# Moving the near-path one-hot construction from VectorE to ScalarE in tile pairs, with weight staging aliased onto the output buffer and the VectorE and GpSimd steps reordered

A Trainium2 kernel in raw Bass, reviewed for correctness before it was run.

## The reference

~~~python
import numpy as np
import jax
import jax.numpy as jnp
def _softmax(x, axis=-1):
    return jax.nn.softmax(x, axis=axis)
def _gelu(x):
    return jax.nn.gelu(x, approximate=True)
def _silu(x):
    return jax.nn.silu(x)
def _sigmoid(x):
    return jax.nn.sigmoid(x)
def _layernorm(x, axis=-1, eps=1e-05):
    m = jnp.mean(x, axis=axis, keepdims=True)
    v = jnp.var(x, axis=axis, keepdims=True)
    return (x - m) / jnp.sqrt(v + eps)
def _scatter_add(tgt, idx, src, axis=0):
    return tgt.at[idx].add(src)
def _segment_sum(src, seg, n):
    return jax.ops.segment_sum(src, seg, n)
kernel_name = 'mk_xattn_seq_d1_seqx_r4_2f63df'
def setup_inputs(seed: int=0):
    np.random.seed(seed)
    _w = jnp.asarray
    def _rec_inputs():
        import jax
        import jax.numpy as jnp
        _rk = jax.random.key(seed)
        x = -0.0003929 + 0.9999 * jax.random.normal(jax.random.fold_in(_rk, 1), (8, 512, 256), jnp.float32)
        _lenS = 512 - jax.random.randint(jax.random.fold_in(_rk, 7), (8,), 0, max(1, 512 // 4) + 1, jnp.int32)
        _lenS2 = 512 - jax.random.randint(jax.random.fold_in(_rk, 8), (8,), 0, max(1, 512 // 4) + 1, jnp.int32)
        _ctx_1024P = jax.random.normal(jax.random.fold_in(_rk, 11), (8, 16, 256), jnp.float32)
        _ctx_1024c = jax.random.dirichlet(jax.random.fold_in(_rk, 511), 0.3 * jnp.ones((16,), jnp.float32), (8, 512))
        _ctx_1024t = jnp.einsum('bsk,bkd->bsd', _ctx_1024c, _ctx_1024P)
        _ctx_1024t = _ctx_1024t * jax.lax.rsqrt(jnp.mean(jnp.square(_ctx_1024t)) + 1e-12) * 0.953939
        ctx_1024 = 0.000227908 + 0.99994 * (_ctx_1024t + 0.3 * jax.random.normal(jax.random.fold_in(_rk, 611), (8, 512, 256), jnp.float32))
        itok_BxS_0_255 = jax.random.randint(jax.random.fold_in(_rk, 12), (8, 512), 0, 64, jnp.int32)
        return (x, ctx_1024, itok_BxS_0_255)
    x, ctx_1024, itok_BxS_0_255 = _rec_inputs()
    def _L0_xattn_setup():
        import jax, jax.numpy as jnp
        import numpy as np
        import math
        EPS_RMS = 1.1920929e-07
        EPS_DEN = 1e-06
        def rmsnorm(x, gamma):
            ms = jnp.mean(x * x, axis=-1, keepdims=True)
            return x * jax.lax.rsqrt(ms + EPS_RMS) * gamma
        key = jax.random.key(seed)
        ks = jax.random.split(key, 8)
        B, T, K, D = (4, 1024, 64, 256)
        x_tokens = jax.random.normal(ks[0], (B, T, D), dtype=jnp.float32)
        ctx = jax.random.normal(ks[1], (B, K, D), dtype=jnp.float32)
        idx = jnp.sort(jax.random.randint(ks[2], (B, T), 0, K), axis=-1)
        s = 1.0 / math.sqrt(D)
        Wq = jax.random.normal(ks[3], (D, D), dtype=jnp.float32) * s
        Wk = jax.random.normal(ks[4], (D, D), dtype=jnp.float32) * s
        Wv = jax.random.normal(ks[5], (D, D), dtype=jnp.float32) * s
        Wo = jax.random.normal(ks[6], (D, D), dtype=jnp.float32) * s
        return {'x_tokens': x_tokens, 'ctx': ctx, 'ctx_index_per_token': idx, 'gamma_q': jnp.ones((D,), jnp.float32), 'gamma_kv': jnp.ones((D,), jnp.float32), 'Wq': Wq, 'Wk': Wk, 'Wv': Wv, 'Wo': Wo}
    _L0_xattn_all = _L0_xattn_setup()
    _L0_xattn_in = {k: v for k, v in _L0_xattn_all.items() if k in ('gamma_q', 'gamma_kv', 'Wq', 'Wk', 'Wv', 'Wo')}
    del _L0_xattn_all
    return {'x': x, 'ctx_1024': ctx_1024, 'itok_BxS_0_255': itok_BxS_0_255, 'L0_xattn_gamma_q': _L0_xattn_in['gamma_q'], 'L0_xattn_gamma_kv': _L0_xattn_in['gamma_kv'], 'L0_xattn_Wq': _L0_xattn_in['Wq'], 'L0_xattn_Wk': _L0_xattn_in['Wk'], 'L0_xattn_Wv': _L0_xattn_in['Wv'], 'L0_xattn_Wo': _L0_xattn_in['Wo']}
def reference(x, ctx_1024, itok_BxS_0_255, L0_xattn_gamma_q, L0_xattn_gamma_kv, L0_xattn_Wq, L0_xattn_Wk, L0_xattn_Wv, L0_xattn_Wo):
    import jax
    import jax.numpy as jnp
    def _L0_xattn_ref(x_tokens, ctx, ctx_index_per_token, gamma_q, gamma_kv, Wq, Wk, Wv, Wo):
        import jax, jax.numpy as jnp
        import numpy as np
        import math
        EPS_RMS = 1.1920929e-07
        EPS_DEN = 1e-06
        def rmsnorm(x, gamma):
            ms = jnp.mean(x * x, axis=-1, keepdims=True)
            return x * jax.lax.rsqrt(ms + EPS_RMS) * gamma
        B, T, D = x_tokens.shape
        K = ctx.shape[1]
        H = 16
        hd = D // H
        def split(x):
            return x.reshape(B, -1, H, hd).transpose(0, 2, 1, 3)
        q = split(rmsnorm(x_tokens, gamma_q) @ Wq.T)
        kn = rmsnorm(ctx, gamma_kv)
        k = split(kn @ Wk.T)
        v = split(kn @ Wv.T)
        ctx_pos = jnp.arange(K)[None, None, :]
        mask = (jnp.abs(ctx_pos - ctx_index_per_token[:, :, None]) <= 1)[:, None]
        scores = jnp.einsum('bhqd,bhkd->bhqk', q, k) / math.sqrt(hd)
        w = jnp.square(jax.nn.relu(scores))
        w = jnp.where(mask, w, 0.0)
        denom = jnp.maximum(w.sum(-1, keepdims=True), EPS_DEN)
        out = jnp.einsum('bhqk,bhkd->bhqd', w / denom, v)
        out = out.transpose(0, 2, 1, 3).reshape(B, T, D)
        return x_tokens + out @ Wo.T
    x = _L0_xattn_ref(x, ctx_1024, itok_BxS_0_255, L0_xattn_gamma_q, L0_xattn_gamma_kv, L0_xattn_Wq, L0_xattn_Wk, L0_xattn_Wv, L0_xattn_Wo)
    return x
_drawn_inputs = setup_inputs
def setup_inputs(seed=0):
    import zlib
    import numpy as np
    out = dict(_drawn_inputs(seed))
    spreads = {'L0_xattn_gamma_q': (1.0, 0.2), 'L0_xattn_gamma_kv': (1.0, 0.2)}
    factors = {}
    for name, (base, spread) in spreads.items():
        noise = np.random.default_rng([zlib.crc32(name.encode()), seed]).standard_normal(out[name].shape)
        drawn = base * np.exp(spread * noise) if base else spread * noise
        out[name] = jnp.asarray(drawn.astype(out[name].dtype))
    for name, factor in factors.items():
        out[name] = (out[name] * factor).astype(out[name].dtype)
    return out
~~~

## The kernel before

This version passed the check below.

~~~python
from contextlib import ExitStack
import concourse.bass as bass
from concourse import mybir
F32 = mybir.dt.float32
F32R = mybir.dt.float32r
I32 = mybir.dt.int32
ALU = mybir.AluOpType
ACT = mybir.ActivationFunctionType
AX = mybir.AxisListType
B, S, D, H = 8, 512, 256, 16
HD = D // H
P = 128
KC = D // P
TPB = S // P
NT = B * TPB
WIN = 3
BLK = 64
ROWS = BLK + WIN - 1
NBLK = S // BLK + 2
EPS_RMS = 1.1920929e-07
EPS_DEN = 1e-06
SQ_SCALE = (HD * EPS_DEN / D) ** 0.5
DEN_LEAST = HD * EPS_DEN * EPS_RMS
AHEAD = 2
LAG = TPB
WARM = 10
PARTS = ((0, 0), (1, 0), (0, 1))
class Path:
    def __init__(self, blocks, ahead):
        self.blocks = blocks
        self.ahead = ahead
    def units(self, b):
        if self.ahead:
            return [(b, b)]
        return [(b * len(self.blocks) + c, c) for c in range(len(self.blocks))]
NEAR = Path([0], True)
ANY = Path(list(range(-1, NBLK - 1)), False)
def is_first(n):
    return isinstance(n, int) and n == 0
def is_last(b):
    return isinstance(b, int) and b == B - 1
def makes_table(path, b):
    return path.ahead and not (isinstance(b, int) and b + AHEAD >= B)
def first_tile(b, i):
    return is_first(b) and i == 0
def wait_all(eng, *waits):
    for _, n in waits:
        if not isinstance(n, int):
            eng.compute_val(n)
    for sem, n in waits:
        eng.wait_ge(sem, n)
def over_batches(eng, body, alone=1):
    for b in range(alone):
        body(b)
    with eng.Fori(alone, B - AHEAD) as b:
        body(b)
    for b in range(B - AHEAD, B):
        body(b)
def window_attention(nc, x_rows, x_cols, ctx_rows, ctx_cols, idx_cols, idx_all, gammas, wq, wkv, wo, out):
    with ExitStack() as stack:
        def sb(name, shape, dt=F32):
            return stack.enter_context(nc.sbuf_tensor(name, shape, dt))
        def pb(name, shape):
            return stack.enter_context(nc.psum_tensor(name, shape, F32))
        def sem(name):
            return stack.enter_context(nc.semaphore(name))
        wkv_raw = sb("wkv_raw", [P, KC, 2 * D])
        wo_raw = sb("wo_raw", [P, KC, D])
        wq_hl = sb("wq_hl", [P, 2, KC, D], F32R)
        wkv_hl = sb("wkv_hl", [P, 2, KC, 2 * D], F32R)
        wo_hl = sb("wo_hl", [P, 2, KC, D], F32R)
        gamma_sb = sb("gamma_sb", [P, 2, KC])
        gq_sb = gamma_sb[:, 0, :]
        gkv_sb = gamma_sb[:, 1, :]
        ident = sb("ident", [P, P])
        ones = sb("ones", [P, P])
        idx_sb = sb("idx_sb", [P, NT], I32)
        idx_max = sb("idx_max", [P, 1])
        idx_min = sb("idx_min", [P, 1])
        above = sb("above", [P, 1])
        outside = sb("outside", [P, 1])
        path_flag = sb("path_flag", [1, 1], I32)
        x_sb = sb("x_sb", [P, NT, D])
        xT = sb("xT", [P, TPB, KC, P])
        xT_hl = sb("xT_hl", [P, TPB, 2, KC, P], F32R)
        idx_bc = sb("idx_bc", [P, B, S], I32)
        row_i32 = sb("row_i32", [P, 1], I32)
        row_and = sb("row_and", [P, 1], I32)
        row_of = sb("row_of", [P, 1])
        onehot = sb("onehot", [P, NBLK, P], F32R)
        cT = sb("cT", [P, NBLK, KC * ROWS])
        cT_hl = sb("cT_hl", [P, 2, KC, ROWS], F32R)
        c_rows = sb("c_rows", [ROWS, NBLK, D])
        c_sq = sb("c_sq", [ROWS, D])
        c_ss = sb("c_ss", [ROWS, NBLK])
        c_var = sb("c_var", [ROWS, NBLK])
        c_root = sb("c_root", [ROWS, NBLK])
        c_r0 = sb("c_r0", [ROWS, NBLK])
        c_r0sq = sb("c_r0sq", [ROWS, NBLK])
        c_vr = sb("c_vr", [ROWS, NBLK])
        c_fix = sb("c_fix", [ROWS, NBLK])
        c_rms = sb("c_rms", [ROWS, NBLK])
        kv_hi = sb("kv_hi", [ROWS, 2 * D], F32R)
        kv_lo = sb("kv_lo", [ROWS, 2 * D], F32R)
        table = sb("table", [P, max(B, NBLK), WIN, 2 * D], F32R)
        x_sq = sb("x_sq", [P, D])
        x_ss = sb("x_ss", [P, TPB])
        q_sb = sb("q_sb", [P, 2, D])
        prod = sb("prod", [P, 2, WIN * D])
        score = sb("score", [P, TPB, WIN * H])
        w_raw = sb("w_raw", [P, 2, WIN * H])
        den = sb("den", [P, 2, H])
        den_max = sb("den_max", [P, 2, H])
        den_inv = sb("den_inv", [P, 2, H])
        w_sb = sb("w_sb", [P, TPB, WIN * H])
        v_sb = sb("v_sb", [P, TPB, WIN * D])
        wq_raw = v_sb[:, TPB - 1, 0:KC * D].rearrange("p (k n) -> p k n", k=KC)
        wv = sb("wv", [P, 2, WIN * D])
        aT_hl = sb("aT_hl", [P, 2, 2, KC, P], F32R)
        o_sb = sb("o_sb", [P, TPB, D])
        k_ps = pb("k_ps", [P, 2, 512])
        v_ps = pb("v_ps", [P, 2, 512])
        q_ps = pb("q_ps", [P, 512])
        a_ps = pb("a_ps", [P, 512])
        o_ps = pb("o_ps", [P, 512])
        kv_ps = pb("kv_ps", [P, 512])
        k_win = k_ps[:, :, :].rearrange("p a b -> p (a b)")
        v_win = v_ps[:, :, :].rearrange("p a b -> p (a b)")
        idx_here = sem("idx_here")
        wkv_here = sem("wkv_here")
        wq_here = sem("wq_here")
        wo_here = sem("wo_here")
        wkv_high = sem("wkv_high")
        wkv_split = sem("wkv_split")
        wq_high = sem("wq_high")
        wq_split = sem("wq_split")
        wo_high = sem("wo_high")
        wo_split = sem("wo_split")
        ones_ready = sem("ones_ready")
        ident_ready = sem("ident_ready")
        outside_step = sem("outside_step")
        outside_summed = sem("outside_summed")
        flag_ready = sem("flag_ready")
        row_step = sem("row_step")
        xT_loaded = [sem(f"xT_loaded{i}") for i in range(0, TPB, 2)]
        xT_high = sem("xT_high")
        xT_split = sem("xT_split")
        x_loaded = sem("x_loaded")
        idx_loaded = sem("idx_loaded")
        ctx_loaded = sem("ctx_loaded")
        ctx_squared = sem("ctx_squared")
        ctx_var = sem("ctx_var")
        ctx_root = sem("ctx_root")
        rms_step = sem("rms_step")
        ctx_rms = sem("ctx_rms")
        cT_high = sem("cT_high")
        cT_split = sem("cT_split")
        kv_ready = sem("kv_ready")
        hi_ready = sem("hi_ready")
        lo_ready = sem("lo_ready")
        table_loaded = sem("table_loaded")
        onehot_ready = sem("onehot_ready")
        x_squared = sem("x_squared")
        q_ready = sem("q_ready")
        q_copied = sem("q_copied")
        k_ready = sem("k_ready")
        v_ready = sem("v_ready")
        v_copied = sem("v_copied")
        prod_ready = sem("prod_ready")
        score_ready = sem("score_ready")
        squared_ready = sem("squared_ready")
        den_step = sem("den_step")
        w_ready = sem("w_ready")
        wv_ready = sem("wv_ready")
        wv_here = sem("wv_here")
        aT_ready = sem("aT_ready")
        aT_high = sem("aT_high")
        aT_split = sem("aT_split")
        o_ready = sem("o_ready")
        o_copied = sem("o_copied")
        res_ready = sem("res_ready")
        end_ready = sem("end_ready")
        stored = sem("stored")
        def weigh(engine, i):
            return engine.tensor_tensor(
                wv[:, i % 2, :].rearrange("p (a d) -> p a d", d=HD), v_sb[:, i, :].rearrange("p (a d) -> p a d", d=HD),
                w_sb[:, i, :].unsqueeze(2).to_broadcast([P, WIN * H, HD]), ALU.mult)
        def a_bank(t):
            return (a_ps, q_ps)[t % 2]
        def o_bank(t):
            return (o_ps, kv_ps)[t % 2]
        block = stack.enter_context(nc.Block())
        def either(eng, run):
            eng.wait_ge(flag_ready, 1)
            flag = eng.value_load(path_flag[0:1, 0:1], min_val=0, max_val=P)
            with eng.If(flag == 0):
                run(NEAR)
            with eng.Else():
                run(ANY)
        @block.sync
        def _(sp):
            def load_columns(b, i):
                sp.dma_start(xT[:, i:i + 2, :, :], x_cols[b, i // 2]).then_inc(xT_loaded[i // 2], 16)
            def load_tokens(b):
                if not is_first(b):
                    sp.wait_ge(x_loaded, b * 16)
                    sp.wait_ge(idx_loaded, b * 16)
                sp.dma_start(idx_bc[:, b, :], idx_cols[b].partition_broadcast(P)).then_inc(idx_loaded, 16)
                sp.dma_start(x_sb[:, :, :].rearrange("p (b i) d -> p b i d", i=TPB)[:, b, :, :],
                             x_rows[b]).then_inc(x_loaded, 16)
            sp.dma_start(idx_sb[:, :], idx_all).then_inc(idx_here, 16)
            sp.dma_start(gamma_sb[:, :, :], gammas).then_inc(wkv_here, 16)
            sp.dma_start(wkv_raw[:, :, :], wkv).then_inc(wkv_here, 16)
            sp.dma_start(cT[:, 0:1, :], ctx_cols[0:1, 1].rearrange("b p k r -> p b (k r)")).then_inc(ctx_loaded, 16)
            sp.dma_start(c_rows[:, 0:1, :], ctx_rows[0:1, 1].rearrange("b r d -> r b d")).then_inc(ctx_loaded, 16)
            sp.dma_start(wq_raw[:, :, :], wq).then_inc(wq_here, 16)
            load_columns(0, 0)
            load_tokens(0)
            sp.wait_ge(ctx_loaded, 32)
            sp.dma_start(cT[:, 1:B, :], ctx_cols[1:B, 1].rearrange("b p k r -> p b (k r)")).then_inc(ctx_loaded, 16)
            sp.dma_start(c_rows[:, 1:B, :], ctx_rows[1:B, 1].rearrange("b r d -> r b d")).then_inc(ctx_loaded, 16)
            load_columns(0, 2)
            sp.dma_start(wo_raw[:, :, :], wo).then_inc(wo_here, 16)
            def load_context(b):
                if not is_first(b):
                    sp.wait_ge(cT_split, b * NBLK)
                sp.wait_ge(ctx_loaded, (b + 2) * 32)
                sp.wait_ge(ctx_squared, b * NBLK) if not is_first(b) else None
                sp.dma_start(c_rows[:, :, :], ctx_rows[b].rearrange("c r d -> r c d")).then_inc(ctx_loaded, 16)
                sp.dma_start(cT[:, :, :], ctx_cols[b].rearrange("c p k r -> p c (k r)")).then_inc(ctx_loaded, 16)
            def place_table(u, slot, tiles=None):
                if tiles is None:
                    sp.wait_ge(hi_ready, u + 1)
                else:
                    wait_all(sp, (v_ready, tiles), (hi_ready, u + 1))
                dst = table[:, slot, :, :]
                for j in range(WIN):
                    sp.dma_start(dst[0:BLK, j, :].bitcast(F32), kv_hi[j:j + BLK, :].bitcast(F32)).then_inc(table_loaded, 16)
                sp.wait_ge(lo_ready, u + 1)
                for j in range(WIN):
                    sp.dma_start(dst[BLK:P, j, :].bitcast(F32), kv_lo[j:j + BLK, :].bitcast(F32)).then_inc(table_loaded, 16)
            def store(b, i):
                if is_last(b):
                    sp.wait_ge(end_ready, i + 2)
                else:
                    sp.wait_ge(res_ready, TPB * b + i + 2)
                rows = x_sb[:, :, :].rearrange("p (b i) d -> p b i d", i=TPB)
                sp.dma_start(out[b][:, i:i + 2, :], rows[:, b, i:i + 2, :]).then_inc(stored, 16)
            def run(path):
                if path.ahead:
                    place_table(0, 0)
                def body(b):
                    if not path.ahead:
                        load_context(b)
                        for u, slot in path.units(b):
                            place_table(u, slot, TPB * b if slot == 0 and not is_first(b) else None)
                    if path.ahead and not (is_first(b) or is_last(b)):
                        place_table(b + 1, b + 1)
                    for i in range(0, TPB, 2):
                        if not is_last(b):
                            sp.wait_ge(xT_split, TPB * b + i + 2)
                            load_columns(b + 1, i)
                        if i == 0 and not is_last(b):
                            load_tokens(b + 1)
                        if path.ahead and first_tile(b, i):
                            place_table(1, 1)
                    if not (isinstance(b, int) and b < 2):
                        store(b - 2, 0)
                        store(b - 2, 2)
                over_batches(sp, body, alone=2)
                for b in range(B - 2, B):
                    store(b, 0)
                    store(b, 2)
                sp.wait_ge(stored, 16 * 2 * B)
            either(sp, run)
        @block.gpsimd
        def _(pool):
            nc.gpsimd.memset(ones[:, :], 1.0).then_inc(ones_ready, 1)
            nc.gpsimd.iota(row_i32[:, :], pattern=[[0, 1]], base=0, channel_multiplier=1).then_inc(row_step, 1)
            pool.wait_ge(ones_ready, 1)
            nc.gpsimd.affine_select(out=ident[:, :], in_=ones[:, :], compare_op=ALU.is_equal, fill=0.0, base=0,
                                    pattern=[[-1, P]], channel_multiplier=1).then_inc(ident_ready, 1)
            def split_columns(t, i):
                pool.wait_ge(xT_high, t + 1)
                nc.gpsimd.tensor_tensor(xT_hl[:, i, 1, :, :], xT[:, i, :, :], xT_hl[:, i, 0, :, :].bitcast(F32),
                                        ALU.subtract).then_inc(xT_split, 1)
            def residual(t, i):
                pool.wait_ge(o_copied, t + 1)
                nc.gpsimd.tensor_tensor(x_sb[:, t, :], o_sb[:, i % TPB, :], x_sb[:, t, :], ALU.add).then_inc(res_ready, 1)
            def run(path):
                split_columns(0, 0)
                split_columns(1, 1)
                pool.wait_ge(wo_here, 16)
                nc.gpsimd.tensor_copy(wo_hl[:, 0, :, :], wo_raw[:, :, :]).then_inc(wo_high, 1)
                pool.wait_ge(wo_high, 1)
                nc.gpsimd.tensor_tensor(wo_hl[:, 1, :, :], wo_raw[:, :, :], wo_hl[:, 0, :, :].bitcast(F32),
                                        ALU.subtract).then_inc(wo_split, 1)
                for i in range(2, TPB):
                    split_columns(i, i)
                def body(b):
                    for i in range(TPB):
                        t = TPB * b + i
                        if not is_last(b):
                            split_columns(t + TPB, i)
                        if is_last(b) and i == 2:
                            residual(t - 3, (i + 1) % TPB)
                            continue
                        pool.wait_ge(w_ready, 2 * b + i // 2 + 1)
                        pool.wait_ge(v_copied, t + 1)
                        if not is_first(b) or i >= 2:
                            pool.wait_ge(aT_ready, t - 1)
                        weigh(nc.gpsimd, i).then_inc(wv_ready, 1)
                        if not (is_first(b) and i < 3) and not (is_last(b) and i == 3):
                            residual(t - 3, (i + 1) % TPB)
                over_batches(pool, body)
            either(pool, run)
        @block.scalar
        def _(act):
            act.wait_ge(ones_ready, 1)
            nc.scalar.activation(c_root[0:1, 0:1], ones[0:1, 0:1], ACT.Sqrt)
            def ctx_square(u, slot, loads):
                act.wait_ge(ctx_loaded, loads)
                if not is_first(u):
                    act.wait_ge(ctx_squared, u)
                nc.scalar.activation(c_sq[:, :], c_rows[:, slot, :], ACT.Square,
                                     accum_out=c_ss[:, :].unsqueeze(2)[:, slot, :]).then_inc(ctx_squared, 1)
            def ctx_sqrt(g, slots):
                act.wait_ge(ctx_var, g + 1)
                nc.scalar.activation(c_root[:, slots], c_var[:, slots], ACT.Sqrt).then_inc(ctx_root, 1)
            def ctx_high(u, slot):
                if isinstance(u, int) and u < 2:
                    act.wait_ge(ctx_loaded, 32 * (u + 1))
                if not is_first(u):
                    act.wait_ge(kv_ready, u)
                nc.scalar.activation(cT_hl[:, 0, :, :].rearrange("p k r -> p (k r)"), cT[:, slot, :],
                                     ACT.Copy).then_inc(cT_high, 1)
            def kv_high(g, u, slot):
                act.wait_ge(kv_ready, u + 1)
                act.wait_ge(ctx_rms, g + 1)
                if not is_first(u):
                    act.wait_ge(table_loaded, u * 32 * WIN)
                nc.scalar.activation(kv_hi[:, :], kv_ps[0:ROWS, :], ACT.Copy,
                                     scale=c_rms[:, :].unsqueeze(2)[:, slot, :]).then_inc(hi_ready, 1)
            def columns_high(t, i, loads):
                act.wait_ge(xT_loaded[i // 2], loads)
                nc.scalar.activation(xT_hl[:, i, 0, :, :], xT[:, i, :, :], ACT.Copy).then_inc(xT_high, 1)
            def attention_high(t, i, bank=a_ps):
                act.wait_ge(aT_ready, t + 1)
                nc.scalar.activation(aT_hl[:, i % 2, 0, :, :].rearrange("p k t -> p (k t)"), bank[:, 0:D],
                                     ACT.Copy).then_inc(aT_high, 1)
            def copy_out(t, i):
                act.wait_ge(o_ready, t + 1)
                nc.scalar.activation(o_sb[:, i % TPB, :], o_ps[:, 0:D], ACT.Copy).then_inc(o_copied, 1)
            def run(path):
                act.wait_ge(wkv_here, 32)
                for k in range(KC):
                    nc.scalar.activation(wkv_hl[:, 0, k, :], wkv_raw[:, k, :], ACT.Copy,
                                         scale=gkv_sb[:, k:k + 1]).then_inc(wkv_high, 1)
                    if path.ahead and k == 0:
                        ctx_square(0, 0, 32)
                if path.ahead:
                    ctx_high(0, 0)
                    ctx_sqrt(0, slice(0, 1))
                act.wait_ge(wq_here, 16)
                for k in range(KC):
                    last = nc.scalar.activation(wq_hl[:, 0, k, :], wq_raw[:, k, :], ACT.Copy, scale=gq_sb[:, k:k + 1])
                last.then_inc(wq_high, 1)
                columns_high(0, 0, 16)
                columns_high(1, 1, 16)
                if path.ahead:
                    kv_high(0, 0, 0)
                if path.ahead:
                    ctx_high(1, 1)
                    for u in range(1, B):
                        ctx_square(u, u, 64)
                    ctx_sqrt(1, slice(1, B))
                def body(b):
                    if not path.ahead:
                        for u, slot in path.units(b):
                            ctx_square(u, slot, 32 * (b + 3))
                        ctx_sqrt(b, slice(0, NBLK))
                        for u, slot in path.units(b):
                            ctx_high(u, slot)
                            kv_high(b, u, slot)
                    for i in range(TPB):
                        t = TPB * b + i
                        if not is_first(b):
                            attention_high(t - LAG, i)
                        if makes_table(path, b) and i == 0:
                            ctx_high(b + AHEAD, b + AHEAD)
                        act.wait_ge(q_ready, t + 1)
                        if not is_first(b) or i >= 2:
                            act.wait_ge(prod_ready, t - 1)
                        nc.scalar.activation(q_sb[:, i % 2, :], q_ps[:, 0:D], ACT.Copy).then_inc(q_copied, 1)
                        if i < 2:
                            if not is_first(b):
                                act.wait_ge(q_ready, t - 1)
                            columns_high(t + 2, i + 2, 16 * (b + 1))
                        elif not is_last(b):
                            act.wait_ge(q_ready, t - 1)
                            columns_high(t + 2, i - 2, 16 * (b + 2))
                        if path.ahead and first_tile(b, i):
                            kv_high(1, 1, 1)
                        if makes_table(path, b) and i == 3:
                            kv_high(1, b + AHEAD, b + AHEAD)
                        act.wait_ge(v_ready, t + 1)
                        if not is_first(b):
                            act.wait_ge(wv_ready, t - TPB + 1)
                        nc.scalar.activation(v_sb[:, i, :], v_win[:, 0:WIN * D], ACT.Copy).then_inc(v_copied, 1)
                        if i == 0:
                            act.wait_ge(x_loaded, 16 * (b + 1))
                        if not first_tile(b, i):
                            act.wait_ge(x_squared, t)
                        if not is_first(b):
                            act.wait_ge(w_ready, 2 * b + i // 2 - 1)
                        nc.scalar.activation(x_sq[:, :], x_sb[:, t, :], ACT.Square, scale=SQ_SCALE,
                                             accum_out=x_ss[:, i:i + 1]).then_inc(x_squared, 1)
                        if not is_first(b):
                            copy_out(t - LAG, i)
                over_batches(act, body)
                for t in range(NT - LAG, NT):
                    attention_high(t, t, a_bank(t))
            either(act, run)
        @block.vector
        def _(dve):
            dve.wait_ge(idx_here, 16)
            nc.vector.tensor_reduce(idx_max[:, :], idx_sb[:, :], AX.X, ALU.max)
            nc.vector.tensor_reduce(idx_min[:, :], idx_sb[:, :], AX.X, ALU.min).then_inc(outside_step, 1)
            dve.wait_ge(outside_step, 1)
            nc.vector.tensor_scalar(above[:, :], idx_max[:, :], float(BLK - 1), None, ALU.is_gt).then_inc(outside_step, 1)
            dve.wait_ge(outside_step, 2)
            nc.vector.scalar_tensor_tensor(outside[:, :], idx_min[:, :], 0.0, above[:, :], ALU.is_lt,
                                           ALU.max).then_inc(outside_step, 1)
            dve.wait_ge(row_step, 1)
            nc.vector.tensor_scalar(row_and[:, :], row_i32[:, :], BLK - 1, None, ALU.bitwise_and).then_inc(row_step, 1)
            dve.wait_ge(row_step, 2)
            nc.vector.tensor_copy(row_of[:, :], row_and[:, :]).then_inc(row_step, 1)
            dve.wait_ge(outside_summed, 1)
            nc.vector.tensor_copy(path_flag[0:1, 0:1], q_ps[0:1, 0:1]).then_inc(flag_ready, 1)
            dve.wait_ge(row_step, 3)
            def ctx_variance(g, slots, n):
                dve.wait_ge(ctx_squared, n)
                if not is_first(g):
                    dve.wait_ge(ctx_rms, g)
                nc.vector.tensor_scalar(c_var[:, slots], c_ss[:, slots], 1.0 / D, EPS_RMS, ALU.mult, ALU.add).then_inc(ctx_var, 1)
            def ctx_norms(g, slots):
                dve.wait_ge(ctx_root, g + 1)
                nc.vector.reciprocal(c_r0[:, slots], c_root[:, slots]).then_inc(rms_step, 1)
                dve.wait_ge(rms_step, 4 * g + 1)
                nc.vector.tensor_tensor(c_r0sq[:, slots], c_r0[:, slots], c_r0[:, slots], ALU.mult).then_inc(rms_step, 1)
                dve.wait_ge(rms_step, 4 * g + 2)
                nc.vector.tensor_tensor(c_vr[:, slots], c_r0sq[:, slots], c_var[:, slots], ALU.mult).then_inc(rms_step, 1)
                dve.wait_ge(rms_step, 4 * g + 3)
                nc.vector.tensor_scalar(c_fix[:, slots], c_vr[:, slots], -0.5, 1.5, ALU.mult, ALU.add).then_inc(rms_step, 1)
                dve.wait_ge(rms_step, 4 * g + 4)
                nc.vector.tensor_tensor(c_rms[:, slots], c_r0[:, slots], c_fix[:, slots], ALU.mult).then_inc(ctx_rms, 1)
            def ctx_low(u, slot):
                dve.wait_ge(cT_high, u + 1)
                nc.vector.tensor_tensor(cT_hl[:, 1, :, :].rearrange("p k r -> p (k r)"), cT[:, slot, :],
                                        cT_hl[:, 0, :, :].rearrange("p k r -> p (k r)").bitcast(F32),
                                        ALU.subtract).then_inc(cT_split, 1)
            def kv_low(u, slot):
                dve.wait_ge(hi_ready, u + 1)
                nc.vector.scalar_tensor_tensor(kv_lo[:, :], kv_ps[0:ROWS, :], c_rms[:, :].unsqueeze(2)[:, slot, :],
                                               kv_hi[:, :].bitcast(F32), ALU.mult, ALU.subtract).then_inc(lo_ready, 1)
            idx_tiles = idx_bc[:, :, :].rearrange("p b (i t) -> p (b i) t", t=P)
            def make_onehot(path, t, i):
                for c, blk in enumerate(path.blocks):
                    last = nc.vector.tensor_scalar(onehot[:, i if path.ahead else c, :], idx_tiles[:, t, :],
                                                   float(BLK * blk), row_of[:, :], ALU.subtract, ALU.is_equal)
                last.then_inc(onehot_ready, 1)
            def onehot_ahead(path, b, i):
                t = TPB * b + i
                if not path.ahead:
                    if not first_tile(b, i):
                        dve.wait_ge(v_ready, t)
                    make_onehot(path, t, i)
                elif not (is_last(b) and i >= 2):
                    if i == 2:
                        dve.wait_ge(idx_loaded, 16 * (b + 2))
                    if not is_first(b) or i >= 2:
                        dve.wait_ge(v_ready, t - 1)
                    make_onehot(path, t + 2, (i + 2) % TPB)
            def attention_low(t, i, bank=a_ps):
                dve.wait_ge(aT_high, t + 1)
                nc.vector.tensor_tensor(aT_hl[:, i % 2, 1, :, :].rearrange("p k t -> p (k t)"), bank[:, 0:D],
                                        aT_hl[:, i % 2, 0, :, :].rearrange("p k t -> p (k t)").bitcast(F32),
                                        ALU.subtract).then_inc(aT_split, 1)
            def residual(t):
                dve.wait_ge(o_ready, t + 1)
                nc.vector.tensor_tensor(x_sb[:, t, :], o_bank(t)[:, 0:D], x_sb[:, t, :], ALU.add).then_inc(end_ready, 1)
            def weights(b, i):
                pair = 2 * b + i // 2 - 1
                t = TPB * b + i
                at = (i - 2) % TPB
                both = slice(at, at + 2)
                def square():
                    dve.wait_ge(score_ready, t)
                    nc.vector.scalar_tensor_tensor(w_raw[:, :, :], score[:, both, :], 0.0, score[:, both, :],
                                                   ALU.max, ALU.mult).then_inc(squared_ready, 1)
                def sums():
                    dve.wait_ge(squared_ready, pair + 1)
                    nc.vector.tensor_reduce(den[:, :, :], w_raw[:, :, :].rearrange("p t (j h) -> p t h j", j=WIN),
                                            AX.X, ALU.add).then_inc(den_step, 1)
                def bound():
                    dve.wait_ge(den_step, 3 * pair + 1)
                    dve.wait_ge(x_squared, t)
                    nc.vector.scalar_tensor_tensor(den_max[:, :, :], x_ss[:, both].unsqueeze(2).to_broadcast([P, 2, H]),
                                                   DEN_LEAST, den[:, :, :], ALU.add, ALU.max).then_inc(den_step, 1)
                def invert():
                    dve.wait_ge(den_step, 3 * pair + 2)
                    nc.vector.reciprocal(den_inv[:, :, :], den_max[:, :, :]).then_inc(den_step, 1)
                def normalize():
                    dve.wait_ge(den_step, 3 * pair + 3)
                    nc.vector.tensor_tensor(
                        w_sb[:, both, :].rearrange("p t (j h) -> p t j h", j=WIN),
                        w_raw[:, :, :].rearrange("p t (j h) -> p t j h", j=WIN),
                        den_inv[:, :, :].unsqueeze(2).to_broadcast([P, 2, WIN, H]), ALU.mult).then_inc(w_ready, 1)
                return square, sums, bound, invert, normalize
            def run(path):
                for k in range(KC):
                    dve.wait_ge(wkv_high, k + 1)
                    nc.vector.scalar_tensor_tensor(wkv_hl[:, 1, k, :], wkv_raw[:, k, :], gkv_sb[:, k:k + 1],
                                                   wkv_hl[:, 0, k, :].bitcast(F32), ALU.mult,
                                                   ALU.subtract).then_inc(wkv_split, 1)
                    if path.ahead and k == 0:
                        ctx_variance(0, slice(0, 1), 1)
                if path.ahead:
                    ctx_low(0, 0)
                    ctx_norms(0, slice(0, 1))
                dve.wait_ge(wq_high, 1)
                for k in range(KC):
                    last = nc.vector.scalar_tensor_tensor(wq_hl[:, 1, k, :], wq_raw[:, k, :], gq_sb[:, k:k + 1],
                                                          wq_hl[:, 0, k, :].bitcast(F32), ALU.mult, ALU.subtract)
                last.then_inc(wq_split, 1)
                if path.ahead:
                    kv_low(0, 0)
                    ctx_low(1, 1)
                    dve.wait_ge(idx_loaded, 16)
                    make_onehot(path, 0, 0)
                    make_onehot(path, 1, 1)
                    ctx_variance(1, slice(1, B), B)
                    ctx_norms(1, slice(1, B))
                def body(b):
                    if not path.ahead:
                        ctx_variance(b, slice(0, NBLK), NBLK * (b + 1))
                        ctx_norms(b, slice(0, NBLK))
                        for u, slot in path.units(b):
                            ctx_low(u, slot)
                            kv_low(u, slot)
                        dve.wait_ge(idx_loaded, 16 * (b + 1))
                    for i in range(TPB):
                        t = TPB * b + i
                        steps = [lambda: None] * 5
                        if i % 2 == 0 and (not is_first(b) or i > 0):
                            steps = weights(b, i)
                        if not is_first(b):
                            attention_low(t - LAG, i)
                        steps[0]()
                        if makes_table(path, b) and i == 0:
                            ctx_low(b + AHEAD, b + AHEAD)
                        if i % 2 == 0 or not path.ahead:
                            onehot_ahead(path, b, i)
                        for step in steps[1:4]:
                            step()
                        dve.wait_ge(q_copied, t + 1)
                        dve.wait_ge(k_ready, t + 1)
                        nc.vector.tensor_tensor(
                            prod[:, i % 2, :].rearrange("p (j d) -> p j d", j=WIN),
                            k_win[:, 0:WIN * D].rearrange("p (j d) -> p j d", j=WIN),
                            q_sb[:, i % 2, :].unsqueeze(1).to_broadcast([P, WIN, D]), ALU.mult).then_inc(prod_ready, 1)
                        steps[4]()
                        if i % 2 == 1 and path.ahead:
                            onehot_ahead(path, b, i)
                        if path.ahead and first_tile(b, i):
                            kv_low(1, 1)
                        if makes_table(path, b) and i == 3:
                            kv_low(b + AHEAD, b + AHEAD)
                        dve.wait_ge(prod_ready, t + 1)
                        nc.vector.tensor_reduce(score[:, i, :], prod[:, i % 2, :].rearrange("p (a d) -> p a d", d=HD),
                                                AX.X, ALU.add).then_inc(score_ready, 1)
                over_batches(dve, body)
                square, sums, bound, invert, normalize = weights(B, 0)
                square()
                attention_low(NT - 4, 0, a_bank(NT - 4))
                sums()
                bound()
                invert()
                normalize()
                dve.wait_ge(w_ready, 2 * B)
                dve.wait_ge(v_copied, NT - 1)
                weigh(nc.vector, TPB - 2).then_inc(wv_here, 1)
                attention_low(NT - 3, 1, a_bank(NT - 3))
                residual(NT - 4)
                attention_low(NT - 2, 2, a_bank(NT - 2))
                residual(NT - 3)
                attention_low(NT - 1, 3, a_bank(NT - 1))
                residual(NT - 2)
                residual(NT - 1)
            either(dve, run)
        @block.tensor
        def _(pe):
            pe.wait_ge(ones_ready, 1)
            pe.wait_ge(outside_step, 3)
            nc.tensor.matmul(q_ps[0:1, 0:1], outside[:, :], ones[:, 0:1], start=True, stop=True).then_inc(outside_summed, 1)
            def warm(n, to):
                for _ in range(n):
                    nc.tensor.matmul(to[:, 0:P], ones[:, :], ones[:, :], start=True, stop=True)
            warm(WARM, kv_ps)
            def project(to, columns, weights_hl, which=range(len(PARTS))):
                for n in which:
                    x, y = PARTS[n]
                    for k in range(KC):
                        last = nc.tensor.matmul(to, columns[:, x, k, :], weights_hl[:, y, k, :],
                                                start=(n == 0 and k == 0), stop=(n == len(PARTS) - 1 and k == KC - 1))
                return last
            def kv_products(b, i):
                return [[], [0], [1, 2], []][i] if is_first(b) else [[0], [1], [2], []][i]
            def kv_project(u, which=range(len(PARTS))):
                if 0 in which:
                    pe.wait_ge(cT_split, u + 1)
                    if not is_first(u):
                        pe.wait_ge(lo_ready, u)
                last = project(kv_ps[0:ROWS, :], cT_hl, wkv_hl, which)
                if len(PARTS) - 1 in which:
                    last.then_inc(kv_ready, 1)
            def gather(path, b, i, to, at, done):
                n = len(path.blocks)
                for j in range(WIN):
                    for c in range(n):
                        last = nc.tensor.matmul(to[:, j * D:(j + 1) * D], onehot[:, i if path.ahead else c, :],
                                                table[:, b if path.ahead else c, j, at:at + D],
                                                start=(c == 0), stop=(c == n - 1))
                last.then_inc(done, 1)
            def transpose_sum(t, i, to=a_ps):
                if isinstance(t, int) and t == NT - 2:
                    pe.wait_ge(wv_here, 1)
                elif isinstance(t, int) and t == NT - 1:
                    pe.wait_ge(wv_ready, NT - 1)
                else:
                    pe.wait_ge(wv_ready, t + 1)
                for k in range(KC):
                    for j in range(WIN):
                        last = nc.tensor.matmul(to[:, k * P:(k + 1) * P], wv[:, i % 2, j * D + k * P:j * D + (k + 1) * P],
                                                ident[:, :], start=(j == 0), stop=(j == WIN - 1), is_transpose=True)
                last.then_inc(aT_ready, 1)
            def project_out(t, i, to=o_ps):
                pe.wait_ge(aT_split, t + 1)
                if isinstance(t, int) and t >= NT - LAG + 2:
                    pe.wait_ge(end_ready, t - (NT - LAG + 1))
                project(to[:, 0:D], aT_hl[:, i % 2], wo_hl).then_inc(o_ready, 1)
            def run(path):
                if path.ahead:
                    kv_project(0, [0, 1])
                pe.wait_ge(wkv_split, KC)
                if path.ahead:
                    kv_project(0, [2])
                pe.wait_ge(wq_split, 1)
                def body(b):
                    if not path.ahead:
                        for u, _ in path.units(b):
                            kv_project(u)
                    for i in range(TPB):
                        t = TPB * b + i
                        if not is_first(b):
                            transpose_sum(t - LAG, i)
                        pe.wait_ge(xT_split, t + 1)
                        if not first_tile(b, i):
                            pe.wait_ge(q_copied, t)
                        project(q_ps[:, 0:D], xT_hl[:, i], wq_hl).then_inc(q_ready, 1)
                        if path.ahead and first_tile(b, i):
                            kv_project(1)
                            warm(WARM, v_win)
                        if i == 0:
                            pe.wait_ge(table_loaded, 32 * WIN * len(path.blocks) * (b + 1))
                        pe.wait_ge(onehot_ready, t + 1)
                        if not first_tile(b, i):
                            pe.wait_ge(prod_ready, t)
                        gather(path, b, i, k_win, 0, k_ready)
                        if not first_tile(b, i):
                            pe.wait_ge(v_copied, t)
                        gather(path, b, i, v_win, D, v_ready)
                        if not is_first(b):
                            project_out(t - LAG, i)
                        if makes_table(path, b) and kv_products(b, i):
                            kv_project(b + AHEAD, kv_products(b, i))
                    if is_first(b):
                        pe.wait_ge(wo_split, 1)
                pe.wait_ge(ident_ready, 1)
                over_batches(pe, body)
                pe.wait_ge(q_copied, NT)
                transpose_sum(NT - LAG, 0)
                for t in range(NT - LAG, NT):
                    if t + 1 < NT:
                        transpose_sum(t + 1, t + 1, a_bank(t + 1))
                    project_out(t, t, o_bank(t))
            either(pe, run)
def kernel(x, ctx_1024, itok_BxS_0_255, L0_xattn_gamma_q, L0_xattn_gamma_kv, L0_xattn_Wq, L0_xattn_Wk, L0_xattn_Wv,
           L0_xattn_Wo):
    import numpy as np
    import concourse.bacc as bacc
    from concourse.bass_utils import run_bass_kernel_spmd
    x, ctx, idx = np.asarray(x), np.asarray(ctx_1024), np.asarray(itok_BxS_0_255)
    wq, wk, wv, wo = (np.asarray(w) for w in (L0_xattn_Wq, L0_xattn_Wk, L0_xattn_Wv, L0_xattn_Wo))
    gq, gkv = np.asarray(L0_xattn_gamma_q), np.asarray(L0_xattn_gamma_kv)
    def chunked(a):
        return np.ascontiguousarray(a.reshape(KC, P, -1).transpose(1, 0, 2))
    x_rows = x.reshape(B, P, TPB, D)
    x_cols = x_rows.reshape(B, P, TPB // 2, 2, KC, P).transpose(0, 2, 5, 3, 4, 1)
    idx_cols = idx.reshape(B, P, TPB).transpose(0, 2, 1).reshape(B, S)
    pad = np.zeros((B, BLK + 1, D), ctx.dtype)
    padded = np.concatenate([pad, ctx, pad], axis=1)
    blocks = np.stack([padded[:, c * BLK:c * BLK + ROWS] for c in range(NBLK)], axis=1)
    ctx_cols = blocks.reshape(B, NBLK, ROWS, KC, P).transpose(0, 1, 4, 3, 2)
    arrays = {
        "x_rows": x_rows, "x_cols": x_cols, "ctx_rows": blocks, "ctx_cols": ctx_cols, "idx_cols": idx_cols,
        "idx_all": idx.reshape(P, NT), "gammas": np.stack([gq, gkv]).reshape(2, KC, P).transpose(2, 0, 1),
        "wq": chunked(wq.T), "wkv": chunked(np.concatenate([wk.T, wv.T], axis=1)), "wo": chunked(wo.T),
    }
    arrays = {n: np.ascontiguousarray(a) for n, a in arrays.items()}
    nc = bacc.Bacc("TRN2", target_bir_lowering=False, num_devices=1)
    aps = {n: nc.dram_tensor(n, a.shape, mybir.dt.from_np(a.dtype), kind="ExternalInput").ap() for n, a in arrays.items()}
    out = nc.dram_tensor("out", (B, P, TPB, D), F32, kind="ExternalOutput").ap()
    window_attention(nc, **aps, out=out)
    r = run_bass_kernel_spmd(nc, [arrays], core_ids=[0])
    return r.results[0]["out"].reshape(B, S, D)
~~~

## The change

The change takes one-hot building off VectorE on the near path. ScalarE now builds two tiles at a time, as `Abs(idx - row)` into `far` and then `Relu(1 - far)` into two `onehot` slots. The two halves sit in neighbouring tiles, so that the wait on the first costs little. VectorE's weight steps are spread between its other work, and the last GpSimd residual moves behind the last weighing. `wkv_raw` now lives in `o_sb`, which is idle during the preamble, to pay for the new buffer.

~~~diff
--- before.py
+++ after.py
@@ -63,9 +63,8 @@
         def pb(name, shape):
             return stack.enter_context(nc.psum_tensor(name, shape, F32))
         def sem(name):
             return stack.enter_context(nc.semaphore(name))
-        wkv_raw = sb("wkv_raw", [P, KC, 2 * D])
         wo_raw = sb("wo_raw", [P, KC, D])
         wq_hl = sb("wq_hl", [P, 2, KC, D], F32R)
         wkv_hl = sb("wkv_hl", [P, 2, KC, 2 * D], F32R)
         wo_hl = sb("wo_hl", [P, 2, KC, D], F32R)
@@ -86,8 +85,10 @@
         idx_bc = sb("idx_bc", [P, B, S], I32)
         row_i32 = sb("row_i32", [P, 1], I32)
         row_and = sb("row_and", [P, 1], I32)
         row_of = sb("row_of", [P, 1])
+        minus_row = sb("minus_row", [P, 1])
+        far = sb("far", [P, 2 * P])
         onehot = sb("onehot", [P, NBLK, P], F32R)
         cT = sb("cT", [P, NBLK, KC * ROWS])
         cT_hl = sb("cT_hl", [P, 2, KC, ROWS], F32R)
         c_rows = sb("c_rows", [ROWS, NBLK, D])
@@ -117,8 +118,9 @@
         wq_raw = v_sb[:, TPB - 1, 0:KC * D].rearrange("p (k n) -> p k n", k=KC)
         wv = sb("wv", [P, 2, WIN * D])
         aT_hl = sb("aT_hl", [P, 2, 2, KC, P], F32R)
         o_sb = sb("o_sb", [P, TPB, D])
+        wkv_raw = o_sb[:, :, :].rearrange("p t d -> p (t d)").rearrange("p (k n) -> p k n", k=KC)
         k_ps = pb("k_ps", [P, 2, 512])
         v_ps = pb("v_ps", [P, 2, 512])
         q_ps = pb("q_ps", [P, 512])
         a_ps = pb("a_ps", [P, 512])
@@ -159,8 +161,9 @@
         hi_ready = sem("hi_ready")
         lo_ready = sem("lo_ready")
         table_loaded = sem("table_loaded")
         onehot_ready = sem("onehot_ready")
+        far_ready = sem("far_ready")
         x_squared = sem("x_squared")
         q_ready = sem("q_ready")
         q_copied = sem("q_copied")
         k_ready = sem("k_ready")
@@ -180,8 +183,10 @@
         o_copied = sem("o_copied")
         res_ready = sem("res_ready")
         end_ready = sem("end_ready")
         stored = sem("stored")
+        idx_pairs = idx_bc[:, :, :].rearrange("p b (i t) -> p (b i) t", t=2 * P)
+        idx_tiles = idx_bc[:, :, :].rearrange("p b (i t) -> p (b i) t", t=P)
         def weigh(engine, i):
             return engine.tensor_tensor(
                 wv[:, i % 2, :].rearrange("p (a d) -> p a d", d=HD), v_sb[:, i, :].rearrange("p (a d) -> p a d", d=HD),
                 w_sb[:, i, :].unsqueeze(2).to_broadcast([P, WIN * H, HD]), ALU.mult)
@@ -302,16 +307,17 @@
                         t = TPB * b + i
                         if not is_last(b):
                             split_columns(t + TPB, i)
                         if is_last(b) and i == 2:
-                            residual(t - 3, (i + 1) % TPB)
                             continue
                         pool.wait_ge(w_ready, 2 * b + i // 2 + 1)
                         pool.wait_ge(v_copied, t + 1)
                         if not is_first(b) or i >= 2:
                             pool.wait_ge(aT_ready, t - 1)
                         weigh(nc.gpsimd, i).then_inc(wv_ready, 1)
-                        if not (is_first(b) and i < 3) and not (is_last(b) and i == 3):
+                        if is_last(b) and i == 3:
+                            residual(NT - LAG - 1, 3)
+                        elif not is_first(b) or i == 3:
                             residual(t - 3, (i + 1) % TPB)
                 over_batches(pool, body)
             either(pool, run)
         @block.scalar
@@ -343,8 +349,12 @@
                                      scale=c_rms[:, :].unsqueeze(2)[:, slot, :]).then_inc(hi_ready, 1)
             def columns_high(t, i, loads):
                 act.wait_ge(xT_loaded[i // 2], loads)
                 nc.scalar.activation(xT_hl[:, i, 0, :, :], xT[:, i, :, :], ACT.Copy).then_inc(xT_high, 1)
+            def index_distance(pair):
+                nc.scalar.activation(far[:, :], idx_pairs[:, pair, :], ACT.Abs, bias=minus_row[:, :]).then_inc(far_ready, 1)
+            def make_onehot(i):
+                nc.scalar.activation(onehot[:, i:i + 2, :].rearrange("p i t -> p (i t)"), far[:, :], ACT.Relu, bias=1.0, scale=-1.0).then_inc(onehot_ready, 2)
             def attention_high(t, i, bank=a_ps):
                 act.wait_ge(aT_ready, t + 1)
                 nc.scalar.activation(aT_hl[:, i % 2, 0, :, :].rearrange("p k t -> p (k t)"), bank[:, 0:D],
                                      ACT.Copy).then_inc(aT_high, 1)
@@ -367,9 +377,14 @@
                 last.then_inc(wq_high, 1)
                 columns_high(0, 0, 16)
                 columns_high(1, 1, 16)
                 if path.ahead:
+                    act.wait_ge(row_step, 3)
+                    act.wait_ge(idx_loaded, 16)
+                    index_distance(0)
                     kv_high(0, 0, 0)
+                    act.wait_ge(far_ready, 1)
+                    make_onehot(0)
                 if path.ahead:
                     ctx_high(1, 1)
                     for u in range(1, B):
                         ctx_square(u, u, 64)
@@ -402,8 +417,17 @@
                         if path.ahead and first_tile(b, i):
                             kv_high(1, 1, 1)
                         if makes_table(path, b) and i == 3:
                             kv_high(1, b + AHEAD, b + AHEAD)
+                        if path.ahead and i % 2 == 0 and not (is_last(b) and i == 2):
+                            if i == 2:
+                                act.wait_ge(idx_loaded, 16 * (b + 2))
+                            index_distance(2 * b + i // 2 + 1)
+                        if path.ahead and i % 2 == 1 and not (is_last(b) and i == 3):
+                            act.wait_ge(far_ready, 2 * b + i // 2 + 2)
+                            if not first_tile(b, i - 1):
+                                act.wait_ge(v_ready, t - 1)
+                            make_onehot((i + 1) % TPB)
                         act.wait_ge(v_ready, t + 1)
                         if not is_first(b):
                             act.wait_ge(wv_ready, t - TPB + 1)
                         nc.scalar.activation(v_sb[:, i, :], v_win[:, 0:WIN * D], ACT.Copy).then_inc(v_copied, 1)
@@ -433,9 +457,10 @@
                                            ALU.max).then_inc(outside_step, 1)
             dve.wait_ge(row_step, 1)
             nc.vector.tensor_scalar(row_and[:, :], row_i32[:, :], BLK - 1, None, ALU.bitwise_and).then_inc(row_step, 1)
             dve.wait_ge(row_step, 2)
-            nc.vector.tensor_copy(row_of[:, :], row_and[:, :]).then_inc(row_step, 1)
+            nc.vector.tensor_copy(row_of[:, :], row_and[:, :])
+            nc.vector.tensor_scalar(minus_row[:, :], row_and[:, :], -1.0, None, ALU.mult).then_inc(row_step, 1)
             dve.wait_ge(outside_summed, 1)
             nc.vector.tensor_copy(path_flag[0:1, 0:1], q_ps[0:1, 0:1]).then_inc(flag_ready, 1)
             dve.wait_ge(row_step, 3)
             def ctx_variance(g, slots, n):
@@ -462,26 +487,15 @@
             def kv_low(u, slot):
                 dve.wait_ge(hi_ready, u + 1)
                 nc.vector.scalar_tensor_tensor(kv_lo[:, :], kv_ps[0:ROWS, :], c_rms[:, :].unsqueeze(2)[:, slot, :],
                                                kv_hi[:, :].bitcast(F32), ALU.mult, ALU.subtract).then_inc(lo_ready, 1)
-            idx_tiles = idx_bc[:, :, :].rearrange("p b (i t) -> p (b i) t", t=P)
-            def make_onehot(path, t, i):
+            def make_onehots(path, t):
+                if not is_first(t):
+                    dve.wait_ge(v_ready, t)
                 for c, blk in enumerate(path.blocks):
-                    last = nc.vector.tensor_scalar(onehot[:, i if path.ahead else c, :], idx_tiles[:, t, :],
-                                                   float(BLK * blk), row_of[:, :], ALU.subtract, ALU.is_equal)
+                    last = nc.vector.tensor_scalar(onehot[:, c, :], idx_tiles[:, t, :], float(BLK * blk), row_of[:, :],
+                                                   ALU.subtract, ALU.is_equal)
                 last.then_inc(onehot_ready, 1)
-            def onehot_ahead(path, b, i):
-                t = TPB * b + i
-                if not path.ahead:
-                    if not first_tile(b, i):
-                        dve.wait_ge(v_ready, t)
-                    make_onehot(path, t, i)
-                elif not (is_last(b) and i >= 2):
-                    if i == 2:
-                        dve.wait_ge(idx_loaded, 16 * (b + 2))
-                    if not is_first(b) or i >= 2:
-                        dve.wait_ge(v_ready, t - 1)
-                    make_onehot(path, t + 2, (i + 2) % TPB)
             def attention_low(t, i, bank=a_ps):
                 dve.wait_ge(aT_high, t + 1)
                 nc.vector.tensor_tensor(aT_hl[:, i % 2, 1, :, :].rearrange("p k t -> p (k t)"), bank[:, 0:D],
                                         aT_hl[:, i % 2, 0, :, :].rearrange("p k t -> p (k t)").bitcast(F32),
@@ -535,11 +549,8 @@
                 last.then_inc(wq_split, 1)
                 if path.ahead:
                     kv_low(0, 0)
                     ctx_low(1, 1)
-                    dve.wait_ge(idx_loaded, 16)
-                    make_onehot(path, 0, 0)
-                    make_onehot(path, 1, 1)
                     ctx_variance(1, slice(1, B), B)
                     ctx_norms(1, slice(1, B))
                 def body(b):
                     if not path.ahead:
@@ -553,26 +564,25 @@
                         t = TPB * b + i
                         steps = [lambda: None] * 5
                         if i % 2 == 0 and (not is_first(b) or i > 0):
                             steps = weights(b, i)
+                        steps[0]()
                         if not is_first(b):
                             attention_low(t - LAG, i)
-                        steps[0]()
+                        steps[1]()
+                        if not path.ahead:
+                            make_onehots(path, t)
+                        steps[2]()
                         if makes_table(path, b) and i == 0:
                             ctx_low(b + AHEAD, b + AHEAD)
-                        if i % 2 == 0 or not path.ahead:
-                            onehot_ahead(path, b, i)
-                        for step in steps[1:4]:
-                            step()
+                        steps[3]()
                         dve.wait_ge(q_copied, t + 1)
                         dve.wait_ge(k_ready, t + 1)
                         nc.vector.tensor_tensor(
                             prod[:, i % 2, :].rearrange("p (j d) -> p j d", j=WIN),
                             k_win[:, 0:WIN * D].rearrange("p (j d) -> p j d", j=WIN),
                             q_sb[:, i % 2, :].unsqueeze(1).to_broadcast([P, WIN, D]), ALU.mult).then_inc(prod_ready, 1)
                         steps[4]()
-                        if i % 2 == 1 and path.ahead:
-                            onehot_ahead(path, b, i)
                         if path.ahead and first_tile(b, i):
                             kv_low(1, 1)
                         if makes_table(path, b) and i == 3:
                             kv_low(b + AHEAD, b + AHEAD)
~~~

## The check

The check is the build for the chip, then a run in the instruction-level simulator with its race detector on. The run must end, and the outputs must be finite and agree with the reference within bounds. The ways it can end:

A. it passes
B. a data race: two accesses to the same memory (SBUF, PSUM or DRAM) that nothing orders, a PSUM bank conflict among them
C. a semaphore race: a wait that different increments can meet, or an increment or clear that is not ordered with a wait and can change what the wait sees
D. deadlock or hang: instructions wait on each other for ever, whether the build finds the cycle, the simulator stops, or the run times out
E. NaN or inf turns up in an output or on the way
F. wrong values: finite, but they differ from the reference by more than the check allows
G. a read of memory that was never written or still holds another tile's data, or an access out of bounds
H. the build refuses the kernel: no space, an operand or instruction that the hardware rules do not allow, or a check of the builder such as low-precision accumulation
I. the chip stops the program with an error

## The review, before the run

**`far` (single buffer, ScalarE only).** This place deserves the least trust.
- Write then read: `index_distance(p)` raises `far_ready` to p+1. The reader waits for `2 * b + i // 2 + 2`. At i=1 that is 2b+2, set by pair 2b+1. At i=3 it is 2b+3, set by pair 2b+2. Both match.
- Read then overwrite: `make_onehot` at odd tile t reads `far`, and `index_distance` at t+1 overwrites it. ScalarE's waits between them are `v_ready` t+1, `wv_ready`, `x_squared` t, `w_ready`, `o_ready`, `aT_ready`, `q_ready` t+2 and `prod_ready` t. None proves that `make_onehot` completed, because PE sees its increment only at gather t+1, after `q_ready` t+2.
- Only ScalarE's strict FIFO orders this pair. An earlier instruction consumes its inputs before a later one writes, so the data is safe.
- A detector that demands a semaphore for same-engine write-after-read would report it. The existing `x_squared` and `ctx_squared` waits guard same-engine rewrites of scratch, which keeps this doubt open.
- The preamble case is covered: `ctx_square(2)` waits for `ctx_squared` 2, which is later than `make_onehot(0)`.

**`onehot` slots.** At t=4b+1 slots 2 and 3 are rewritten. Their last readers are tiles t-3 and t-2, so `act.wait_ge(v_ready, t - 1)` is exact. At t=4b+3 slots 0 and 1 have the same distance. The skipped wait at b=0, i=1 concerns slots never used.

**`onehot_ready`.** The preamble gives 2, and each odd tile except tile 31 adds 2, for 32 in all. PE waits for t+1. For t=2 it needs 3 and gets 4 from ScalarE tile 1, which does not wait on PE tile 2. The increment of 2 on a compute instruction is new here; the Trainium skill's overview page says compute semaphores step by 1, so a builder refusal is possible.

**Index loads.** Pair 2b+2 lies in batch b+1 and waits for `16 * (b + 2)`. SP issues that load after `xT_split` 4b+2, earlier stores and, except at b=0, `place_table(b+1)`. All of these need only ScalarE work from before tile 4b+2, so there is no cycle. The last pair is 15, in bounds.

**Lost VectorE edges.** PE formerly received VectorE progress through `onehot_ready`. The remaining edges are enough: `k_ps` by `prod_ready`, `a_ps` and `aT_hl` by `aT_split`, `kv_ps` by `lo_ready`, `cT_hl` by `kv_ready` through `cT_high`.

**`wkv_raw` over `o_sb`.** Both hold 1024 floats per partition. VectorE's last read raises `wkv_split`, PE waits for KC, and `o_ready` reaches ScalarE before the first `copy_out`. This is ordered on both paths.

**VectorE reorder.** `square` waits for `score_ready` t, its own earlier work. The `den_step` order is unchanged. `normalize` still follows `attention_low(t-4)`, whose chain proves that the old `w_sb` readers finished. `ctx_low` still precedes anything PE needs from it.

**`row_of`.** It has no increment, but the following `minus_row` does. In-order completion covers it, as for `idx_max` before.

**GpSimd tail.** Tile 30 is weighed on VectorE. Tile 31 is GpSimd's 31st weigh, matching `wv_ready` 31. `residual(27, 3)` follows and makes `res_ready` 28, which `store(6, 2)` awaits. Weighing tile 31 does not need residual 27.

**Far path.** `make_onehots` waits for `v_ready` t and increments once per tile, and PE expects t+1. The supplied indices are 0 to 63, so the near path runs.

**Space.** Freeing 4 KiB and adding about 1 KiB lowers SBUF use.

**Numerics.** Small integers are exact in fp32. `Relu(1 - |d|)` gives exactly 1 at d=0 and 0 elsewhere. Int32 into an activation is new but should convert; bias 1.0 is an ordinary constant.

Chances: A 55%, B 27%, C 2%, D 3%, E 1%, F 2%, G 1%, H 8%, I 1%.

Forecast: A.

## The result

The version failed with a data race.

~~~text
RaceCondition: Single-core race (core 0)
WRITE(far) without proper synchronization with prior op READ(far) which is Activation instruction #32, but this WRITE is only synchronized with Activation instructions through #30.
Prior Instruction I-1315 : ACT Activation out=[dt.float32r@onehot_set+256:[[1280, 128], [1, 256]]] in=[dt.float32@far_set:[[256, 128], [1, 256]], 1, -1, 0] func=ActivationFunctionType.Relu  update:S[onehot_ready]+=2
Current Instruction I-1327 : ACT Activation wait:S[idx_loaded]>=32 out=[dt.float32@far_set:[[256, 128], [1, 256]]] in=[dt.int32@idx_bc_set+512:[[4096, 128], [1, 256]], dt.float32@minus_row_set:[[1, 128], [1, 1]], 1, 0] func=ActivationFunctionType.Abs  update:S[far_ready]++1
~~~

## The repair

A later version passed the same check. Against the failing version:

~~~diff
--- before.py
+++ after.py
@@ -351,6 +351,8 @@
                 act.wait_ge(xT_loaded[i // 2], loads)
                 nc.scalar.activation(xT_hl[:, i, 0, :, :], xT[:, i, :, :], ACT.Copy).then_inc(xT_high, 1)
             def index_distance(pair):
+                if not is_first(pair):
+                    act.wait_ge(onehot_ready, 2 * pair)
                 nc.scalar.activation(far[:, :], idx_pairs[:, pair, :], ACT.Abs, bias=minus_row[:, :]).then_inc(far_ready, 1)
             def make_onehot(i):
                 nc.scalar.activation(onehot[:, i:i + 2, :].rearrange("p i t -> p (i t)"), far[:, :], ACT.Relu, bias=1.0, scale=-1.0).then_inc(onehot_ready, 2)
~~~

## Why

**The fault.** `far` is one buffer with no second copy. ScalarE writes it in `index_distance` and reads it in `make_onehot`, and the next `index_distance` writes it again. The change guards write-then-read with `act.wait_ge(far_ready, 2 * b + i // 2 + 2)`. It has no wait for read-then-overwrite: `index_distance` in the failing version is the bare `Abs` activation.

**The pair in the message.** The current instruction reads `idx_bc_set+512` and waits for `idx_loaded` at 32. A pair is 256 elements, so this is pair 2, and `16 * (b + 2)` is 32 at b=0. It is therefore tile 2, with b=0 and i=2. The prior instruction writes `onehot_set+256`, which are slots 2 and 3, so it is `make_onehot(2)` of tile 1.

**The numbers 32 and 30.** The near-path ScalarE activations can be counted from 1:
- The warm-up `Sqrt` is 1, and the weights and context work are 2 to 8.
- The two `columns_high` are 9 and 10, `index_distance(0)` is 11, `kv_high` is 12 and `make_onehot(0)` is 13.
- `ctx_high(1, 1)` is 14, seven `ctx_square` are 15 to 21, and `ctx_sqrt` is 22.
- Tile 0 has `ctx_high` 23, q copy 24, `columns_high` 25, `kv_high` 26, `index_distance(1)` 27, v copy 28 and square 29.
- Tile 1 has q copy 30, `columns_high` 31 and `make_onehot(2)` 32.

The newest proof that ScalarE has at tile 2 comes through PE. Its q copy waits for `q_ready` 3, and PE raises that only after `pe.wait_ge(q_copied, t)` with t=2. `q_copied` 2 is activation 30.

PE does wait for the increment of `make_onehot`, in `pe.wait_ge(onehot_ready, t + 1)`, but after that projection. The proof thus stops at 30, two short of the read at 32, as the tool says.

Pair 1 escaped because `ctx_square` 2 waits for `ctx_squared` 2. Activation 15 raises that, and 15 comes after `make_onehot(0)` at 13. In the near path's batch loop the same order of steps recurs for later pairs, but only the first report is shown.

**The repair.** `act.wait_ge(onehot_ready, 2 * pair)` inside `index_distance` closes the gap. Before pair p is written, pairs 0 to p-1 have been turned into one-hots. Each adds 2, so 2p is exactly the value that proves the last read of `far` complete. For the failing pair this is 4: 2 from the preamble and 2 from tile 1.

The increments waited for stand earlier in ScalarE's own order, so the wait adds no cycle. `if not is_first(pair)` only skips pair 0, which has nothing to wait for. For pair 1 the wait repeats an order that `ctx_squared` already gave.

The repair has no other lines. It is a true ordering of read before write, not a setting that quiets the detector. Since the repaired version passed, the `wkv_raw` alias, the reordering on VectorE and GpSimd, the increment of 2 and the int32 input needed no correction to pass this check.

The evidence does not settle whether the values in the failing run would have been right, because the race stopped the check first.

## On a chip

Probably only the checker objects: the Trainium skill's "TensorE: Matmul & The Clock Gate" calls ScalarE's queue strict FIFO, and four activations (v copy, square, q copy, `columns_high`) stand between the read and the overwrite in tiles 1 and 2. The stale data measured without a semaphore in "VectorE: DVE Perf Modes" is for read-after-write. Nothing shown measures an overwrite after a read on ScalarE, and no chip run is shown.

## The review in hindsight

The review found the place, named it as deserving the least trust and listed most of the waits in between, ending with "None proves that `make_onehot` completed". That is the tool's finding. The list left out `kv_ready`, `xT_loaded` and `idx_loaded`, which do not prove it either. The review gave B 27% and forecast A.

The step that misled the forecast is "Only ScalarE's strict FIFO orders this pair. An earlier instruction consumes its inputs before a later one writes, so the data is safe." This answers whether the data survives. The check asks whether the detector sees an order, and the forecast leaned without support on queue order counting.

The code held a strong hint. Nothing reads `x_sq`, and only ScalarE writes it. Yet the passing version puts `act.wait_ge(x_squared, t)` before each rewrite, and `c_sq` has the same with `ctx_squared`. Both guard a write after a write, not an overwrite after a read, but if queue order were enough, neither would be needed for that scratch. The review mentioned both waits and left the doubt open, where they should have moved the forecast to B.

## What to carry to other kernels

When work moves to one engine with a single scratch buffer, check both edges: write-then-read, and read-then-overwrite on the next trip. Here the race detector did not accept program order on one engine for the second edge. Find the newest instruction of that engine which a wait proves complete, and compare its position with the last reader's. If the passing code waits on an engine's own semaphore before rewriting scratch that no other engine touches, take that as the rule for new buffers.
